# A change to a kernel

A Trainium2 kernel in raw Bass. Each change is traced through the code before it is run; then its result is given, and at the end why.

## The kernel

This version passes the check below. Parts that the changes do not touch are left out, as marked.

~~~python
import concourse.bass as bass
from concourse import mybir
from contextlib import ExitStack
F32 = mybir.dt.float32
F32R = mybir.dt.float32r
BF16 = mybir.dt.bfloat16
I32 = mybir.dt.int32
U32 = mybir.dt.uint32
ALU = mybir.AluOpType
ACT = mybir.ActivationFunctionType
AX = mybir.AxisListType.X
BANKS = 8
EPS = 1e-5
def flamingo_kernel(nc: bass.Bass, t, out: bass.AP):
    B, TOK, C = t["x"].shape
    SK = t["ctx_1024"].shape[1]
    INNER = t["L0_xattn_w_q"].shape[1]
    DH = 64
    H = INNER // DH
    CH = INNER // 128
    N = B * TOK
    HALF = N // 2
    HB = B // 2
    KHALF = HB * SK
    SCALE0 = float(DH) ** -0.5
    SCALE1 = float(C) ** -0.5
    E = t["L0_ffn_w1"].shape[0]
# ... lines 28 to 32 left out
    HG = 4
    GROUPS = H // HG
    STEPS = B * GROUPS
    TILES = 2 * HALF // 128 + E - 1
    TG = 4
    TGROUPS = -(-TILES // TG)
    SLOTS = TILES * 128
    PAGES = HALF // 128
    RING = 3
    def group_tiles(g):
        return range(TG * g, min(TG * (g + 1), TILES))
    LT, LPV, LY = 3, 4, 7
    X0, X0N = "x", "x normed"
    schedule = []
    def expert_units(p):
        return [(1, p, e) for e in range(E)]
    def route_items(n, p):
        return [("logits", n, p), ("top", n, p), ("hot", n, p), ("weights", n, p), ("wT", n, p), ("b2", n, p)]
    def tile_items(lag=2):
        for j in range(TILES + lag):
            if j < TILES:
                if j % TG == TG - 2 and j // TG + 1 < TGROUPS:
                    schedule.append(("gT", j // TG + 1))
                schedule.append(("upt", j))
            if j >= lag:
                schedule.append(("dnt", j - lag))
    def norm_items(n, p):
        return [("stats", n, p), ("xhat", n, p), ("xT", n, p)]
    AHEAD = 6
    ahead_of_tiles = [(3, 0, E)] + [(3, 0, e) for e in range(AHEAD)]
    behind_tiles = [(3, 1, E)] + [(3, 0, e) for e in range(AHEAD, E)]
    units = expert_units(0) + expert_units(1) + ahead_of_tiles + behind_tiles
    unit_at = {unit: u for u, unit in enumerate(units)}
    chunks_of = {1: HC0, 3: HC1}
    def add_units(mine, between):
        rest = list(between)
        def some():
            if rest:
                schedule.extend(rest.pop(0))
# ... lines 72 to 79 left out
    def parts_of(unit):
        return [("part", *unit, i) for i in range(HB)]
    def add_second_units(mine, between, last, into_last):
        rest = list(between)
        summed = []
        def some():
            if rest:
                schedule.extend(rest.pop(0))
        for unit in mine:
            schedule.extend(("up", *unit, c) for c in range(0, HC1 // 2))
            if last is not None and last[0] == 1:
                schedule.append(("down", *last))
                last = None
            schedule.extend(summed)
            some()
            schedule.extend(("up", *unit, c) for c in range(HC1 // 2, HC1))
            some()
            if last is not None:
                schedule.extend(parts_of(last)[0:HB // 2])
                some()
                schedule.extend(parts_of(last)[HB // 2:])
                some()
                summed = [("down", *last)]
            last = unit
        schedule.extend(parts_of(last)[0:HB // 2])
        schedule.extend(summed)
        schedule.extend(into_last)
        schedule.extend(parts_of(last)[HB // 2:])
        schedule.append(("down", *last))
        return rest
    def one_by_one(items):
        return [[item] for item in items]
# ... lines 112 to 143 left out
    def with_gaps(items, after):
        return [part for item in items for part in ([[item], []] if item[0] in after else [[item]])]
# ... lines 146 to 159 left out
    rest = [[("stats", 2, 1)], sum(rest, []), [("xhat", 2, 1)], [("xT", 2, 1)], [("q1", 1)],
            [("s1", 1), ("s1exp", 1)], [("top", 3, 0), ("tau", 0)], [("hot", 3, 0), ("weights", 3, 0)], [("pT1", 1)],
            [("wT", 3, 0), ("o1", 1), ("stats", 3, 1)],
            [], [("xhat", 3, 1), ("b2", 3, 0)], [("xT", 3, 1)], [("r1", 1)],
            [("logits", 3, 1), ("lexp", 3, 1), ("xbias", 3, 1)], [("top", 3, 1), ("hot", 3, 1)], [],
            [("rank",), *scatters],
            [("tiles",)], [("pages",)], [("tau", 1)], [("weights", 3, 1)],
            [("wT", 3, 1), ("bias",)], [("b2", 3, 1)], [("yslots",)]]
    rest = add_second_units(ahead_of_tiles, rest, units[unit_at[ahead_of_tiles[0]] - 1], [("gT", 0)])
    for items in rest:
        schedule.extend(items)
    tile_items()
    schedule.append(("gather",))
    add_second_units(behind_tiles, [], None, [])
    schedule.insert(-1, ("comb",))
    def by_scalar(item):
        return item[0] == "v0" or item[2] == 1 or (item[0] == "q0" and item[1] % 2 == 1)
    def part_key(item):
        _, n, p, e, i = item
        return ("down2" if (n, p, e) == units[-1] and i >= HB // 2 else "down", n, p, e)
    fill_at = {}
    fills_of_bank = [0] * BANKS
    def plan(key, bank):
        fill_at[key] = (bank, fills_of_bank[bank])
        fills_of_bank[bank] += 1
    FILLS = ("ctxT", "cols", "v0", "k0", "xT", "q0", "logits", "wT", "b2", "k1", "v1", "q1", "s1", "pT1", "o1",
# ... lines 186 to 189 left out
    for item in schedule:
        if item[0] in FILLS and 0 <= step < STEPS + LY - 1:
# ... lines 192 to 194 left out
        elif item[0] in FILLS:
# ... lines 196 to 214 left out
    with ExitStack() as ctx:
        def sb(name, shape, dt=F32):
            return ctx.enter_context(nc.sbuf_tensor(f"{name}_sb", shape, dt))
        def sem(name):
            return ctx.enter_context(nc.semaphore(name))
        bank = [ctx.enter_context(nc.psum_tensor(f"bank{i}", [128, 512], F32)) for i in range(BANKS)]
        bank_full = [sem(f"bank_full{i}") for i in range(BANKS)]
        bank_read = [sem(f"bank_read{i}") for i in range(BANKS)]
        def ps(key):
            return bank[fill_at[key][0]]
        def full(key):
            return bank_full[fill_at[key][0]]
        def read(key):
            return bank_read[fill_at[key][0]]
        def wait_full(eng, key):
            b, n = fill_at[key]
            eng.wait_ge(bank_full[b], n + 1)
        def wait_read(eng, key):
            b, n = fill_at[key]
            eng.wait_ge(bank_read[b], n + 1)
        def open_bank(eng, key):
            b, n = fill_at[key]
            if n:
                eng.wait_ge(bank_read[b], n)
            return bank[b]
        x = sb("x", [128, B, C])
        ctx_tok = sb("ctx_tok", [SK, B, C])
        ctxT = sb("ctxT", [C, B * SK])
        xnT_hi, xnT_lo = sb("xnT_hi", [C, N], F32R), sb("xnT_lo", [C, N], F32R)
        xhat = sb("xhat", [128, B, C])
        xnT = sb("xnT", [C, N])
        w_q = sb("w_q", [C, INNER])
        w_kv = sb("w_kv", [C, 2 * INNER])
        w_out = sb("w_out", [128, CH, C])
        w1 = sb("w1", [C, E, HID0])
        w2 = sb("w2", [128, E, HC0, C])
# ... lines 251 to 254 left out
        wr2 = sb("wr2", [R1, E])
        b2_0 = sb("b2_0", [E, C])
        b2_1 = sb("b2_1", [E, C])
        ROW_B1, ROW_BE1, ROW_BS1 = 0, E * HC0, E * HC0 + E * HC1
        ROW_G = ROW_BS1 + HC1
        ROWS = ROW_G + 5
        col_rows_all = sb("col_rows", [128, 128])
        col_rows, zero_rows = col_rows_all[0:ROWS], col_rows_all[64:128]
        cols = sb("cols", [128, ROWS])
        GAMMA, BETA, BQ, BK, BR1 = range(ROW_G, ROW_G + 5)
        b_out_row = sb("b_out_row", [128, C])
        bv_row = sb("bv_row", [SK, C])
        bs2_row = sb("bs2_row", [128, C])
        gate_b_row = sb("gate_b_row", [128, E])
# ... lines 269 to 286 left out
        top_atf = sb("top_atf", [128, B, 8])
# ... lines 288 to 290 left out
        with ExitStack() as turn1:
            def sb1(name, shape, dt=F32):
                return turn1.enter_context(nc.sbuf_tensor(f"{name}_sb", shape, dt))
# ... lines 294 to 299 left out
        hot = sb("hot", [128, 2, B, E])
# ... lines 301 to 323 left out
        filled = sb("filled", [128, PAGES])
        sel = sb("sel", [128, HB + 1, E], BF16)
        more = sb("more", [128, E, PAGES])
        tiles_of = sb("tiles_of", [128, E])
        lowers = sb("lowers", [128, E, E])
        start_of = sb("start_of", [128, E])
        slot_of = sb("slot_of", [128, HB, E])
        slot_k = sb("slot_k", [128, 2, HB, E])
        slot_f = sb("slot_f", [128, 2, HB])
        slots = sb("slots", [128, 2, HB], I32)
        y_slots = sb("y_slots", [128, 2, HB], I32)
        y_slot_of = sb("y_slot_of", [128, HB, E])
        skipped = sb("skipped", [128, E])
        page_of = sb("page_of", [128, TILES], I32)
        page_f = sb("page_f", [128, TILES])
        past = sb("past", [128, TILES, E])
        tile_ef = sb("tile_ef", [128, TILES])
        tile_e = sb("tile_e", [128, TILES], I32)
# ... lines 342 to 352 left out
        def w1_tile(j):
            per = E * HID0 // HID1
            if j < per:
                return w1[:].rearrange("p e h -> p (e h)")[:, HID1 * j:HID1 * (j + 1)]
            if j < 2 * per:
                return w2[:].rearrange("p e k c -> p (e k c)")[:, HID1 * (j - per):HID1 * (j - per + 1)]
            return w1_after[:, HID1 * (j - 2 * per):HID1 * (j - 2 * per + 1)]
        x_rows = w_kv[:, 0:TILES * C].rearrange("p (j c) -> p j c", c=C)
        y_of = w_q[:, :].rearrange("p (k b c) -> p k b c", k=2, c=C)
        xsT = pT0_all[:].rearrange("p r h q -> p r (h q)")
        hT_t = p0_ring[:].rearrange("p r h k -> p (r h k)")[:, 0:RING * HC1 * 128] \
            .rearrange("p (r c q) -> p r c q", r=RING, q=128)
        xs_hbm = nc.dram_tensor("xs_hbm", (E * HALF, C), F32).ap()
        ys_hbm = nc.dram_tensor("ys_hbm", (SLOTS, C), F32).ap()
        pT0_in_w_q = w_q[0:SK, :].rearrange("p (r h q) -> p r h q", r=2, q=128)
        pT0 = [pT0_own[:, 0], pT0_own[:, 1], pT0_in_w_q[:, 0], pT0_in_w_q[:, 1]]
        split_turn = {0: 0, 1: 2, 3: 4}
        parts = {
            "w_v": (w_kv[:, INNER:], w_v_hi[:], w_v_lo[:]),
            "w_k": (w_kv[:, 0:INNER], w_k_hi[:], w_k_lo[:]),
# ... lines 373 to 401 left out
        router_in = sem("router_in")
        router_exp = sem("router_exp")
        weights_ready = sem("weights_ready")
        stored = sem("stored")
        w1_landed = [sem(f"w1_landed{j}") for j in range(TILES)]
        xs_landed = [sem(f"xs_landed{j}") for j in range(TILES)]
        ys_stored = sem("ys_stored")
        scattered = sem("scattered")
        gathered = [sem(f"gathered{i}") for i in range(HB)]
        tables_ready = sem("tables_ready")
        sel_ready = sem("sel_ready")
        tile_e_ready = sem("tile_e_ready")
        tile_e_map = sem("tile_e_map")
        tile_hot_ready = sem("tile_hot_ready")
        slots_ready = sem("slots_ready")
        y_slots_ready = sem("y_slots_ready")
        def split_cols(name, i):
            width = HID0 if name == "w1" else 512
            return slice(width * i, width * (i + 1))
        def half_of(p):
            if isinstance(p, tuple):
                return slice(*p)
            return slice(HB * p, HB * (p + 1))
        def bcast_rows(src, rows):
            return src.rearrange("(a n) -> a n", a=1).partition_broadcast(rows)
        block = ctx.enter_context(nc.Block())
        LOAD_COUNT = {"cols": 8, "rows": 4, "gates": 3, "router": 5, "wqkv1": 3, "we1": 2, "we2": 2}
        def wait_loaded(eng, name):
            eng.wait_ge(loaded[name], 16 * LOAD_COUNT.get(name, 1))
        row = lambda v: v.rearrange("(a n) -> a n", a=1)
        @block.sync
        def _(sp):
            def load(dst, src, name):
                sp.dma_start(dst, src).then_inc(loaded[name], 16)
            load(ctx_tok[:, 0:HB], t["ctx_1024"][0:HB].rearrange("b s c -> s b c"), "ctx_0")
            load(w_kv[:, INNER:], t["L0_xattn_w_kv"][:, INNER:], "w_v")
# ... lines 438 to 440 left out
            load(w_q[:], t["L0_xattn_w_q"], "w_q")
            sp.wait_ge(zeroed, 1)
            load(col_rows[ROW_B1:ROW_BE1, :], t["L0_ffn_b1"].rearrange("e (k p) -> (e k) p", p=128), "cols")
            load(col_rows[ROW_BE1:ROW_BS1, :], t["L1_ffn_be1"].rearrange("e (k p) -> (e k) p", p=128), "cols")
# ... lines 445 to 454 left out
            load(w_out[:], t["L0_xattn_w_out"].rearrange("(k p) c -> p k c", p=128), "w_out")
            load(w1[:], t["L0_ffn_w1"].rearrange("e c h -> c e h"), "w1")
            load(w2[:], t["L0_ffn_w2"].rearrange("e (k p) c -> p e k c", p=128), "w2")
            load(we2[:, 0:E], t["L1_ffn_We2"].rearrange("e (k p) c -> p e k c", p=128), "we2")
            load(we2[:, E], t["L1_ffn_Ws2"].rearrange("(k p) c -> p k c", p=128), "we2")
            load(xs_hbm.rearrange("(j s) c -> s j c", s=64),
                 zero_rows.unsqueeze(1).broadcast_to([64, E * HALF // 64, C]), "xs_clear")
            wait_full(sp, ("s0", STEPS - 1))
            wait_full(sp, ("o0", STEPS - 1))
            load(we1[:, 0, :], t["L1_ffn_Ws1"], "we1")
            load(we1[:, 1:], t["L1_ffn_We1"].rearrange("e c h -> c e h"), "we1")
            load(be1[:], t["L1_ffn_be1"], "be1")
            e_regs = [ctx.enter_context(sp.register(f"w1_of_tile{j}")) for j in range(TILES)]
            page_regs = [ctx.enter_context(sp.register(f"page_of_tile{j}")) for j in range(TILES)]
            sp.wait_ge(tile_e_ready, 1)
            sp.reg_load(e_regs, tile_e[0:1, :])
            sp.reg_load(page_regs, page_of[0:1, :])
            wait_read(sp, ("down", 1, 1, E - 1))
            def load_w1(js):
                for j in js:
                    e = sp.snap(e_regs[j], min_val=0, max_val=E - 1)
                    sp.dma_start(w1_tile(j), t["L1_ffn_We1"][bass.ds(e, 1), :, :].rearrange("a c h -> (a c) h")) \
                        .then_inc(w1_landed[j], 16)
            load_w1(range(0, TG))
            sp.wait_ge(scattered, 16 * 2 * HB)
            pages = xs_hbm.rearrange("(j s) c -> j s c", s=128)
            for g in range(TGROUPS):
                for j in group_tiles(g):
                    page = sp.snap(page_regs[j], min_val=0, max_val=E * PAGES - 1)
                    sp.dma_start(x_rows[:, j, :], pages[bass.ds(page, 1), :, :].rearrange("a s c -> (a s) c")) \
                        .then_inc(xs_landed[j], 16)
                load_w1(range(TG * (g + 1), min(TG * (g + 2), TILES)))
            for g in range(TGROUPS):
                js = group_tiles(g)
                wait_read(sp, ("dnt", js.stop - 1))
                wait_read(sp, ("dnt", js.stop - 2))
                sp.dma_start(ys_hbm[128 * js.start:128 * js.stop, :].rearrange("(j s) c -> s j c", s=128),
                             x_rows[:, js.start:js.stop, :]).then_inc(ys_stored, 16)
            for i, b in enumerate([*range(HB, B), *range(0, HB, 2)]):
                sp.wait_ge(x_ready, i + 1 if b >= HB else HB + b + 1)
                sp.dma_start(out[b], x[:, b, :]).then_inc(stored, 16)
            sp.wait_ge(stored, 16 * B)
        @block.gpsimd
        def _(pool):
            nc.gpsimd.memset(col_rows_all[:], 0.0).then_inc(zeroed, 1)
            nc.gpsimd.memset(ident[:], 0.0).then_inc(pool_chain, 1)
            pool.wait_ge(pool_chain, 1)
            nc.gpsimd.affine_select(out=ident[:], in_=ident[:], compare_op=ALU.not_equal, fill=1.0,
                                    base=0, pattern=[[-1, 128]], channel_multiplier=1).then_inc(ident_ready, 1)
            nc.gpsimd.memset(minus_half[:], -0.5).then_inc(consts_ready, 1)
            for e in range(E):
                nc.gpsimd.memset(iota_e[:, e:e + 1], float(e)).then_inc(consts_ready, 1)
            pool.wait_ge(consts_ready, E + 1)
            def load(dst, src, name):
                pool.dma_start(dst, src).then_inc(loaded[name], 16)
            late = [
                (bv_row[:], bcast_rows(t["L1_xattn_bv"], SK), "rows"),
# ... lines 512 to 524 left out
            for item in schedule:
                if item[0] == "split":
                    splits += 1
                    if item[1] != "w_v":
                        raw, hi, lo = parts[item[1]]
                        at = split_cols(*item[1:])
                        pool.wait_ge(hi_ready, splits)
                        nc.gpsimd.tensor_tensor(lo[:, at], raw[:, at], hi[:, at].bitcast(F32), ALU.subtract) \
                            .then_inc(lo_ready_pool, 1)
# ... lines 534 to 536 left out
                elif item[0] == "attend" and 0 <= item[1] - 1 < STEPS:
                    j = item[1] - 1
                    pool.wait_ge(recip_ready, j + 1)
                    nc.gpsimd.tensor_tensor(p0[j % 4], p0[j % 4], recip0[:, j % 2, :].unsqueeze(2)
                                            .broadcast_to([128, HG, SK]), ALU.mult).then_inc(probs_ready, 1)
                    if 8 <= j < len(late) + 4:
                        load(*late[j - 4])
                elif item[0] == "consts":
                    wait_full(pool, ("s0", STEPS - 1))
                    wait_full(pool, ("o0", STEPS - 1))
                    nc.gpsimd.memset(ones_m[:], 1.0).then_inc(pool_chain, 1)
                    nc.gpsimd.memset(lowers[:], 1.0).then_inc(pool_chain, 1)
                    pool.wait_ge(pool_chain, 3)
                    nc.gpsimd.affine_select(out=before_m[:], in_=ones_m[:], compare_op=ALU.is_gt, fill=0.0,
                                            base=0, pattern=[[1, 128]], channel_multiplier=-1) \
                        .then_inc(tables_ready, 1)
                    nc.gpsimd.affine_select(out=lower_e[:], in_=lowers[:], compare_op=ALU.is_gt, fill=0.0,
                                            base=0, pattern=[[1, E], [-1, E]], channel_multiplier=0) \
                        .then_inc(tables_ready, 1)
                    for j in range(TILES):
                        nc.gpsimd.memset(iota_j[:, j:j + 1], float(j)).then_inc(tables_ready, 1)
                    for m in range(PAGES):
                        nc.gpsimd.memset(filled[:, m:m + 1], 128.0 * m).then_inc(tables_ready, 1)
                    nc.gpsimd.memset(sel[:, HB, :], 0.0).then_inc(tables_ready, 1)
                elif item[0] == "scatter":
                    i = item[1]
                    if i == 0:
                        pool.wait_ge(slots_ready, 1)
                        pool.wait_ge(loaded["xs_clear"], 16)
                    else:
                        pool.wait_ge(scattered, 16 * 2 * i)
                    for k in range(2):
                        pool.indirect_dma_start(
                            out=xs_hbm, out_offset=bass.IndirectOffsetOnAxis(
                                ap=slots[:, k, i:i + 1].bitcast(U32), axis=0),
                            in_=xhat[:, HB + i, :], in_offset=None).then_inc(scattered, 16)
                elif item[0] == "gather":
                    pool.wait_ge(y_slots_ready, 1)
                    pool.wait_ge(ys_stored, 16 * TGROUPS)
                    for i in range(HB):
                        if i:
                            pool.wait_ge(gathered[i - 1], 16 * 2)
                        for k in range(2):
                            pool.indirect_dma_start(
                                out=y_of[:, k, i, :], out_offset=None, in_=ys_hbm,
                                in_offset=bass.IndirectOffsetOnAxis(
                                    ap=y_slots[:, k, i:i + 1].bitcast(U32), axis=0)).then_inc(gathered[i], 16)
                elif item[0] == "stats":
                    p = item[2]
                    bs = half_of(p)
                    norms += 1
                    pool.wait_ge(var_ready, norms)
                    nc.gpsimd.tensor_tensor(rstd[:, bs], veps[:, bs], minus_half[:, bs], ALU.pow) \
                        .then_inc(rstd_ready, 1)
        @block.scalar
        def _(act):
            def copy_out(key, dst, src):
                wait_full(act, key)
                nc.scalar.copy(dst, src).then_inc(read(key), 1)
            shifted = biases1 = 0
            gates_done = False
            for item in schedule:
                kind = item[0]
                if kind == "split":
# ... lines 601 to 603 left out
                    wait_loaded(act, name)
                    nc.scalar.copy(hi[:, at], raw[:, at]).then_inc(hi_ready, 1)
                elif kind == "v0":
                    _, b, p = item
# ... lines 608 to 615 left out
                elif kind == "q0" and by_scalar(item):
                    _, c, p = item
                    wait_full(act, item)
                    nc.scalar.mul(qT[:, c, HALF * p:HALF * (p + 1)], ps(item)[:, :], SCALE0).then_inc(read(item), 1)
                elif kind == "attend":
                    i = item[1]
# ... lines 622 to 665 left out
                elif kind == "up":
# ... lines 667 to 675 left out
                    nc.scalar.activation(hT[:, u % 2, c, :], ps(item)[:, :], ACT.Relu if n == 1 else ACT.Silu,
                                         bias=cols[:, col:col + 1]).then_inc(read(item), 1)
                elif kind == "upt":
                    j = item[1]
                    if j >= RING:
                        wait_full(act, ("dnt", j - RING))
                    if j == 0:
                        wait_read(act, ("bias",))
                    wait_full(act, item)
                    for c in range(HC1):
                        last = nc.scalar.activation(hT_t[:, j % RING, c, :], ps(item)[:, 128 * c:128 * (c + 1)],
                                                    ACT.Silu, bias=bias_t[:, c, j:j + 1])
                    last.then_inc(read(item), 1)
            for b in range(1, HB, 2):
                act.wait_ge(x_ready, HB + b + 1)
                act.dma_start(out[b], x[:, b, :]).then_inc(stored, 16)
        @block.vector
        def _(dve):
            chain = [0]
            def link(ins):
                chain[0] += 1
                ins.then_inc(dve_chain, 1)
                dve.wait_ge(dve_chain, chain[0])
            def copy_out(key, dst, src):
                wait_full(dve, key)
                nc.vector.tensor_copy(dst, src).then_inc(read(key), 1)
            def split_two(raw, hi, lo, signal):
                link(nc.vector.tensor_copy(hi, raw))
                nc.vector.tensor_tensor(lo, raw, hi.bitcast(F32), ALU.subtract).then_inc(signal, 1)
            def pick_slots(of, dst, signal):
                for k in range(2):
                    last = nc.vector.tensor_tensor(slot_k[:, k], hot[:, k, HB:B], of[:], ALU.mult)
                link(last)
                link(nc.vector.tensor_reduce(slot_f[:], slot_k[:], AX, ALU.add))
                nc.vector.tensor_copy(dst, slot_f[:]).then_inc(signal, 1)
            def attend(i):
                if i < STEPS:
                    key = ("s0", i)
                    s = ps(key)[:, 0:HG * SK].rearrange("p (h k) -> p h k", h=HG)
                    wait_full(dve, key)
                    if i % 2 and i >= 2:
                        wait_read(dve, ("s0", i - 2))
                    if i % 2:
                        nc.vector.tensor_reduce(negmax[:, 1, :], s, AX, ALU.max, negate=True).then_inc(bias0_ready, 1)
                    else:
                        link(nc.vector.tensor_reduce(negmax[:, 0, :], s, AX, ALU.max))
                        if i >= 4:
                            wait_full(dve, ("pT0", i - 4))
                        nc.vector.tensor_tensor(p0[i % 4], s, negmax[:, 0, :].unsqueeze(2)
                                                .broadcast_to([128, HG, SK]), ALU.subtract).then_inc(read(key), 1)
                j = i - 1
                if 0 <= j < STEPS:
                    if j % 2:
                        wait_read(dve, ("s0", j))
                    else:
                        dve.wait_ge(exps0_ready, j // 2 + 1)
                    link(nc.vector.tensor_reduce(sum0[:, j % 2, :], p0[j % 4], AX, ALU.add))
                    if j >= 2:
                        dve.wait_ge(probs_ready, j - 1)
                    nc.vector.reciprocal(recip0[:, j % 2, :], sum0[:, j % 2, :]).then_inc(recip_ready, 1)
                j = i - LY
                if 0 <= j < STEPS and j % GROUPS == GROUPS - 1:
                    b = j // GROUPS
                    key = ("y0", b)
                    wait_full(dve, key)
                    nc.vector.scalar_tensor_tensor(out=x[:, b, :], in0=ps(key)[:, 0:C], scalar=gA[:, 0:1],
                                                   in1=x[:, b, :], op0=ALU.mult, op1=ALU.add) \
                        .then_inc(read(key), 1)
                    wait_read(dve, key)
            norms = 0
# ... lines 746 to 749 left out
            for item in schedule:
# ... lines 751 to 825 left out
                elif kind == "logits":
# ... lines 827 to 830 left out
                    wait_full(dve, item)
                    nc.vector.tensor_tensor(logits[:, bs], lg, bias, ALU.add).then_inc(read(item), 1)
                    wait_read(dve, item)
                    link(nc.vector.tensor_reduce(small[:, bs], logits[:, bs], AX, ALU.max))
# ... lines 835 to 855 left out
                elif kind == "hot":
# ... lines 857 to 859 left out
                    for k in range(2):
                        last = nc.vector.tensor_tensor(
                            hot[:, k, bs], top_atf[:, bs, k:k + 1].broadcast_to([128, HB, E]),
                            iota_e[:].unsqueeze(1).broadcast_to([128, HB, E]), ALU.is_equal)
                    link(last)
                    if n == 3 and p == 1:
                        dve.wait_ge(tables_ready, 2 + TILES + PAGES + 1)
                        nc.vector.tensor_tensor(sel[:, 0:HB, :], hot[:, 0, bs], hot[:, 1, bs], ALU.add) \
                            .then_inc(sel_ready, 1)
                elif kind == "weights":
                    _, n, p = item
                    bs = half_of(p)
                    gate = tanhs[:, 2:3] if n == 1 else tanhs[:, 3:4]
# ... lines 873 to 885 left out
                    link(nc.vector.tensor_tensor(wts[:, bs], hotw[:, 0], hotw[:, 1], ALU.add))
                    nc.vector.tensor_scalar(wts[:, bs], wts[:, bs], gate, None, ALU.mult).then_inc(weights_ready, 1)
                    weight_sets += 1
                    dve.wait_ge(weights_ready, weight_sets)
                elif kind == "rank":
                    wait_full(dve, item)
                    link(nc.vector.scalar_tensor_tensor(
                        out=slot_of[:], in0=iota_e[:].unsqueeze(1).broadcast_to([128, HB, E]), scalar=float(HALF),
                        in1=ps(item)[:, 0:HB * E].rearrange("p (b e) -> p b e", e=E), op0=ALU.mult, op1=ALU.add))
                    pick_slots(slot_of, slots[:], slots_ready)
                elif kind == "tiles":
                    key = ("rank",)
                    ranks = ps(key)[:, 0:HB * E].rearrange("p (b e) -> p b e", e=E)
                    totals = ps(key)[:, HB * E:(HB + 1) * E]
                    link(nc.vector.tensor_tensor(more[:], totals.unsqueeze(2).broadcast_to([128, E, PAGES]),
                                                 filled[:].unsqueeze(1).broadcast_to([128, E, PAGES]), ALU.is_gt))
                    link(nc.vector.tensor_reduce(tiles_of[:], more[:], AX, ALU.add))
                    link(nc.vector.tensor_tensor(lowers[:], tiles_of[:].unsqueeze(1).broadcast_to([128, E, E]),
                                                 lower_e[:], ALU.mult))
                    link(nc.vector.tensor_reduce(start_of[:], lowers[:], AX, ALU.add))
                    nc.vector.scalar_tensor_tensor(
                        out=y_slot_of[:], in0=start_of[:].unsqueeze(1).broadcast_to([128, HB, E]), scalar=128.0,
                        in1=ranks, op0=ALU.mult, op1=ALU.add).then_inc(read(key), 1)
                    link(nc.vector.tensor_tensor(
                        past[:, :, 1:E], start_of[:, 1:E].unsqueeze(1).broadcast_to([128, TILES, E - 1]),
                        iota_j[:].unsqueeze(2).broadcast_to([128, TILES, E - 1]), ALU.is_le))
                    link(nc.vector.tensor_reduce(tile_ef[:], past[:, :, 1:E], AX, ALU.add))
                    nc.vector.tensor_copy(tile_e[:], tile_ef[:]).then_inc(tile_e_map, 1)
                elif kind == "pages":
                    key = ("rank",)
                    link(nc.vector.tensor_scalar(skipped[:], tiles_of[:], -1.0, float(PAGES), ALU.mult, ALU.add))
                    link(nc.vector.tensor_tensor(
                        past[:, :, 1:E], past[:, :, 1:E],
                        skipped[:, 0:E - 1].unsqueeze(1).broadcast_to([128, TILES, E - 1]), ALU.mult))
                    link(nc.vector.tensor_reduce(page_f[:], past[:, :, 1:E], AX, ALU.add))
                    link(nc.vector.tensor_tensor(page_f[:], page_f[:], iota_j[:], ALU.add))
                    dve.wait_ge(tile_e_map, 1)
                    nc.vector.tensor_scalar(page_of[:], page_f[:], float(E * PAGES - 1), None, ALU.min) \
                        .then_inc(tile_e_ready, 1)
                    link(nc.vector.tensor_tensor(lowers[:, 0, :], ident[:, 0:E], iota_e[:], ALU.mult))
                    link(nc.vector.tensor_reduce(iota_p[:], lowers[:, 0, :], AX, ALU.add))
                    nc.vector.tensor_scalar(tile_hot[:], tile_ef[0:E, :], iota_p[0:E, 0:1], None, ALU.is_equal) \
                        .then_inc(tile_hot_ready, 1)
                    wait_read(dve, key)
                elif kind == "yslots":
                    pick_slots(y_slot_of, y_slots[:], y_slots_ready)
                elif kind == "bias":
                    copy_out(item, bias_t[:].rearrange("p c j -> p (c j)"), ps(item)[:, 0:HC1 * TILES])
                elif kind == "gT":
                    g = item[1]
                    js = group_tiles(g)
                    if g >= 2:
                        wait_full(dve, ("upt", group_tiles(g - 2).stop - 1))
                    copy_out(item, xsT[:, g % 2, 0:128 * len(js)], ps(item)[:, 0:128 * len(js)])
                elif kind == "dnt":
                    copy_out(item, x_rows[:, item[1], :], ps(item)[:, 0:C])
                elif kind == "comb":
                    for i in range(HB):
                        b = HB + i
                        dve.wait_ge(gathered[i], 16 * 2)
                        for k in range(2):
                            last = nc.vector.scalar_tensor_tensor(out=x[:, b, :], in0=y_of[:, k, i, :],
# ... lines 948 to 955 left out
                elif kind == "b2":
                    xs = x[:, half_of(item[2]), :].rearrange("p b c -> p (b c)")
                    wait_full(dve, item)
                    nc.vector.tensor_tensor(xs, ps(item)[:, :], xs, ALU.add).then_inc(read(item), 1)
                    wait_read(dve, item)
                elif kind == "k1":
                    p = item[1]
                    wait_full(dve, item)
                    nc.vector.tensor_scalar(k1T[:, KHALF * p:KHALF * (p + 1)], ps(item)[:, 0:KHALF],
                                            cols[:, BK:BK + 1], None, ALU.add).then_inc(read(item), 1)
                elif kind == "v1":
                    wait_full(dve, item)
                    nc.vector.tensor_tensor(v1[:, half_of(item[1]), :],
                                            ps(item)[0:SK, :].rearrange("p (b c) -> p b c", c=C),
                                            bv_row[:].unsqueeze(1).broadcast_to([SK, HB, C]), ALU.add) \
                        .then_inc(read(item), 1)
                elif kind == "q1":
                    p = item[1]
# ... lines 974 to 1020 left out
            def attend(i):
                if i < STEPS and i % 2 == 0:
                    b, g = i // GROUPS, i % GROUPS
                    dst = [open_bank(pe, ("s0", i)), open_bank(pe, ("s0", i + 1))]
                    for j in range(HG):
                        c = (g // 2) * HG + j
                        if b % HB == 0:
                            wait_read(pe, ("q0", c, b // HB))
                            wait_read(pe, ("k0", c, b // HB))
                        for odd in range(2):
                            r0 = DH * odd
                            last = nc.tensor.matmul(dst[odd][:, SK * j:SK * (j + 1)],
                                                    qT[r0:r0 + DH, c, 128 * b:128 * (b + 1)],
                                                    kT[r0:r0 + DH, c, SK * b:SK * (b + 1)], start=True, stop=True)
                            if j == HG - 1:
                                last.then_inc(full(("s0", i + odd)), 1)
                m = i - LT
                if 0 <= m < STEPS:
                    key = ("pT0", m)
                    dst = open_bank(pe, key)
                    pe.wait_ge(probs_ready, m + 1)
                    for j in range(HG):
                        last = nc.tensor.transpose(dst[0:SK, 128 * j:128 * (j + 1)], p0[m % 4][:, j, :], ident[:])
                    last.then_inc(full(key), 1)
                m = i - LPV
                if 0 <= m < STEPS and m % 2:
                    key = ("o0", m)
                    b, half = m // GROUPS, (m % GROUPS) // 2
                    dst = open_bank(pe, key)
                    for k in range(2):
                        wait_read(pe, ("pT0", m - k))
                    if half == 0:
                        wait_read(pe, ("v0", b, 0))
                        wait_read(pe, ("v0", b, 1))
                    for j in range(HG):
                        for odd in range(2):
                            last = nc.tensor.matmul(dst[DH * odd:DH * (odd + 1), 128 * j:128 * (j + 1)],
                                                    v0[:, b, 2 * (half * HG + j) + odd, :],
                                                    pT0[(m - 1 + odd) % 4][:, j, :], start=True, stop=True)
                    last.then_inc(full(key), 1)
                m = i - LY
                if 0 <= m < STEPS and m % GROUPS == GROUPS - 1:
                    b = m // GROUPS
                    key = ("y0", b)
                    dst = open_bank(pe, key)
                    if b == 0:
                        wait_loaded(pe, "w_out")
                    wait_read(pe, ("o0", m))
                    wait_read(pe, ("o0", m - 2))
                    for c in range(CH):
                        last = nc.tensor.matmul(dst[:, 0:C], oT[:, b % 2, c, :], w_out[:, c, :],
                                                start=(c == 0), stop=(c == CH - 1))
                    last.then_inc(full(key), 1)
            seen = set()
            def first(name):
                if name not in seen:
                    seen.add(name)
                    wait_loaded(pe, name)
            def product(dst, lhsT, rhs, cols_l, cols_r):
                (lh, ll), (rh, rl) = lhsT, rhs
                nc.tensor.matmul(dst, lh[:, cols_l], rl[:, cols_r], start=True, stop=False)
                nc.tensor.matmul(dst, lh[:, cols_l], rh[:, cols_r], start=False, stop=False)
                return nc.tensor.matmul(dst, ll[:, cols_l], rh[:, cols_r], start=False, stop=True)
# ... lines 1084 to 1285 left out
_OUT = ((8, 128, 128), "float32")
def kernel(**inputs):
# ... lines 1288 to 1293 left out
    for name, value in inputs.items():
        a = _np.ascontiguousarray(value)
        arrays[f"in_{name}"] = a
        tensors[name] = nc.dram_tensor(f"in_{name}", a.shape, _mybir.dt.from_np(a.dtype),
                                       kind="ExternalInput").ap()
    out = nc.dram_tensor("out_0", _OUT[0], _mybir.dt.from_np(_np.dtype(_OUT[1])), kind="ExternalOutput").ap()
# ... lines 1300 to 1303 left out
~~~

## The check

Each version is built for the chip and then run in the instruction-level simulator with its race detector on. The run must end, and the outputs must be finite and agree with the reference within bounds. A version can fail by a data race, a semaphore race, a deadlock, NaN or inf, wrong values, a read of memory that it has not written, or a refusal by the build. The simulator fills memory that was never written with NaN and refuses most reads of bytes that still belong to an earlier tile. The race detector takes semaphore waits and drains, with what follows from them, as order. Queue order serves between TensorE's matmuls and transposes, except in the row-tile case below; on another engine it does not order a compute instruction's write after an earlier compute instruction's read, whatever the distance. It also counts as data races, when nothing orders them, two engines on one PSUM bank and 32-partition quadrant, reads included; two matmuls from different row tiles of one tiling mode into one bank and quadrant; and two Pool instructions in which different Q7 cores both read or both write the same 16 partitions, the cores being counted from each operand's start partition. A wait on an engine's compute instruction covers its earlier compute instructions. Most reads of SBUF or PSUM bytes last written under another tensor's name are refused, padding included.

## Change 1, to the kernel above

~~~diff
--- before.py
+++ after.py
@@ -39,6 +39,8 @@
     SLOTS = TILES * 128
     PAGES = HALF // 128
     RING = 3
+    CW = C + 2
+    YROWS = HALF + 1
     def group_tiles(g):
         return range(TG * g, min(TG * (g + 1), TILES))
     LT, LPV, LY = 3, 4, 7
@@ -58,7 +60,7 @@
                 schedule.append(("dnt", j - lag))
     def norm_items(n, p):
         return [("stats", n, p), ("xhat", n, p), ("xT", n, p)]
-    AHEAD = 6
+    AHEAD = 7
     ahead_of_tiles = [(3, 0, E)] + [(3, 0, e) for e in range(AHEAD)]
     behind_tiles = [(3, 1, E)] + [(3, 0, e) for e in range(AHEAD, E)]
     units = expert_units(0) + expert_units(1) + ahead_of_tiles + behind_tiles
@@ -164,12 +166,11 @@
             [("logits", 3, 1), ("lexp", 3, 1), ("xbias", 3, 1)], [("top", 3, 1), ("hot", 3, 1)], [],
             [("rank",), *scatters],
             [("tiles",)], [("pages",)], [("tau", 1)], [("weights", 3, 1)],
-            [("wT", 3, 1), ("bias",)], [("b2", 3, 1)], [("yslots",)]]
+            [("wT", 3, 1), ("bias",)], [("b2", 3, 1)]]
     rest = add_second_units(ahead_of_tiles, rest, units[unit_at[ahead_of_tiles[0]] - 1], [("gT", 0)])
     for items in rest:
         schedule.extend(items)
     tile_items()
-    schedule.append(("gather",))
     add_second_units(behind_tiles, [], None, [])
     schedule.insert(-1, ("comb",))
     def by_scalar(item):
@@ -241,7 +242,8 @@
         ctx_tok = sb("ctx_tok", [SK, B, C])
         ctxT = sb("ctxT", [C, B * SK])
         xnT_hi, xnT_lo = sb("xnT_hi", [C, N], F32R), sb("xnT_lo", [C, N], F32R)
-        xhat = sb("xhat", [128, B, C])
+        xhat_wide = sb("xhat", [128, B, CW])
+        xhat = xhat_wide[:, :, 0:C]
         xnT = sb("xnT", [C, N])
         w_q = sb("w_q", [C, INNER])
         w_kv = sb("w_kv", [C, 2 * INNER])
@@ -258,8 +260,8 @@
         ROW_B1, ROW_BE1, ROW_BS1 = 0, E * HC0, E * HC0 + E * HC1
         ROW_G = ROW_BS1 + HC1
         ROWS = ROW_G + 5
-        col_rows_all = sb("col_rows", [128, 128])
-        col_rows, zero_rows = col_rows_all[0:ROWS], col_rows_all[64:128]
+        col_rows_all = sb("col_rows", [128, CW])
+        col_rows, zero_rows = col_rows_all[0:ROWS, 0:128], col_rows_all[64:128]
         cols = sb("cols", [128, ROWS])
         GAMMA, BETA, BQ, BK, BR1 = range(ROW_G, ROW_G + 5)
         b_out_row = sb("b_out_row", [128, C])
@@ -331,8 +333,9 @@
         slot_k = sb("slot_k", [128, 2, HB, E])
         slot_f = sb("slot_f", [128, 2, HB])
         slots = sb("slots", [128, 2, HB], I32)
-        y_slots = sb("y_slots", [128, 2, HB], I32)
-        y_slot_of = sb("y_slot_of", [128, HB, E])
+        targets = sb("targets", [128, TILES], I32)
+        target_f = sb("target_f", [128, TILES])
+        second = sb("second", [128, TILES])
         skipped = sb("skipped", [128, E])
         page_of = sb("page_of", [128, TILES], I32)
         page_f = sb("page_f", [128, TILES])
@@ -357,13 +360,14 @@
             if j < 2 * per:
                 return w2[:].rearrange("p e k c -> p (e k c)")[:, HID1 * (j - per):HID1 * (j - per + 1)]
             return w1_after[:, HID1 * (j - 2 * per):HID1 * (j - 2 * per + 1)]
-        x_rows = w_kv[:, 0:TILES * C].rearrange("p (j c) -> p j c", c=C)
+        x_rows_wide = w_kv[:, 0:TILES * CW].rearrange("p (j c) -> p j c", c=CW)
+        x_rows = x_rows_wide[:, :, 0:C]
         y_of = w_q[:, :].rearrange("p (k b c) -> p k b c", k=2, c=C)
         xsT = pT0_all[:].rearrange("p r h q -> p r (h q)")
         hT_t = p0_ring[:].rearrange("p r h k -> p (r h k)")[:, 0:RING * HC1 * 128] \
             .rearrange("p (r c q) -> p r c q", r=RING, q=128)
-        xs_hbm = nc.dram_tensor("xs_hbm", (E * HALF, C), F32).ap()
-        ys_hbm = nc.dram_tensor("ys_hbm", (SLOTS, C), F32).ap()
+        xs_hbm = nc.dram_tensor("xs_hbm", (E * HALF, CW), F32).ap()
+        ys_hbm = nc.dram_tensor("ys_hbm", (2 * YROWS, C), F32).ap()
         pT0_in_w_q = w_q[0:SK, :].rearrange("p (r h q) -> p r h q", r=2, q=128)
         pT0 = [pT0_own[:, 0], pT0_own[:, 1], pT0_in_w_q[:, 0], pT0_in_w_q[:, 1]]
         split_turn = {0: 0, 1: 2, 3: 4}
@@ -405,7 +409,6 @@
         stored = sem("stored")
         w1_landed = [sem(f"w1_landed{j}") for j in range(TILES)]
         xs_landed = [sem(f"xs_landed{j}") for j in range(TILES)]
-        ys_stored = sem("ys_stored")
         scattered = sem("scattered")
         gathered = [sem(f"gathered{i}") for i in range(HB)]
         tables_ready = sem("tables_ready")
@@ -414,7 +417,8 @@
         tile_e_map = sem("tile_e_map")
         tile_hot_ready = sem("tile_hot_ready")
         slots_ready = sem("slots_ready")
-        y_slots_ready = sem("y_slots_ready")
+        targets_ready = sem("targets_ready")
+        returned = sem("returned")
         def split_cols(name, i):
             width = HID0 if name == "w1" else 512
             return slice(width * i, width * (i + 1))
@@ -458,7 +462,7 @@
             load(we2[:, 0:E], t["L1_ffn_We2"].rearrange("e (k p) c -> p e k c", p=128), "we2")
             load(we2[:, E], t["L1_ffn_Ws2"].rearrange("(k p) c -> p k c", p=128), "we2")
             load(xs_hbm.rearrange("(j s) c -> s j c", s=64),
-                 zero_rows.unsqueeze(1).broadcast_to([64, E * HALF // 64, C]), "xs_clear")
+                 zero_rows.unsqueeze(1).broadcast_to([64, E * HALF // 64, CW]), "xs_clear")
             wait_full(sp, ("s0", STEPS - 1))
             wait_full(sp, ("o0", STEPS - 1))
             load(we1[:, 0, :], t["L1_ffn_Ws1"], "we1")
@@ -481,15 +485,14 @@
             for g in range(TGROUPS):
                 for j in group_tiles(g):
                     page = sp.snap(page_regs[j], min_val=0, max_val=E * PAGES - 1)
-                    sp.dma_start(x_rows[:, j, :], pages[bass.ds(page, 1), :, :].rearrange("a s c -> (a s) c")) \
+                    sp.dma_start(x_rows_wide[:, j, :], pages[bass.ds(page, 1), :, :].rearrange("a s c -> (a s) c")) \
                         .then_inc(xs_landed[j], 16)
                 load_w1(range(TG * (g + 1), min(TG * (g + 2), TILES)))
-            for g in range(TGROUPS):
-                js = group_tiles(g)
-                wait_read(sp, ("dnt", js.stop - 1))
-                wait_read(sp, ("dnt", js.stop - 2))
-                sp.dma_start(ys_hbm[128 * js.start:128 * js.stop, :].rearrange("(j s) c -> s j c", s=128),
-                             x_rows[:, js.start:js.stop, :]).then_inc(ys_stored, 16)
+            sp.wait_ge(returned, 16 * TILES)
+            for i in range(HB):
+                for k in range(2):
+                    at = YROWS * k + 1 + 128 * i
+                    sp.dma_start(y_of[:, k, i, :], ys_hbm[at:at + 128, :]).then_inc(gathered[i], 16)
             for i, b in enumerate([*range(HB, B), *range(0, HB, 2)]):
                 sp.wait_ge(x_ready, i + 1 if b >= HB else HB + b + 1)
                 sp.dma_start(out[b], x[:, b, :]).then_inc(stored, 16)
@@ -558,6 +561,9 @@
                     for m in range(PAGES):
                         nc.gpsimd.memset(filled[:, m:m + 1], 128.0 * m).then_inc(tables_ready, 1)
                     nc.gpsimd.memset(sel[:, HB, :], 0.0).then_inc(tables_ready, 1)
+                    for b in range(HB):
+                        nc.gpsimd.iota(xhat_wide[:, HB + b, C:C + 1], [[0, 1]], base=1 + 128 * b, channel_multiplier=1,
+                                       allow_small_or_imprecise_dtypes=True).then_inc(tables_ready, 1)
                 elif item[0] == "scatter":
                     i = item[1]
                     if i == 0:
@@ -569,18 +575,15 @@
                         pool.indirect_dma_start(
                             out=xs_hbm, out_offset=bass.IndirectOffsetOnAxis(
                                 ap=slots[:, k, i:i + 1].bitcast(U32), axis=0),
-                            in_=xhat[:, HB + i, :], in_offset=None).then_inc(scattered, 16)
-                elif item[0] == "gather":
-                    pool.wait_ge(y_slots_ready, 1)
-                    pool.wait_ge(ys_stored, 16 * TGROUPS)
-                    for i in range(HB):
-                        if i:
-                            pool.wait_ge(gathered[i - 1], 16 * 2)
-                        for k in range(2):
-                            pool.indirect_dma_start(
-                                out=y_of[:, k, i, :], out_offset=None, in_=ys_hbm,
-                                in_offset=bass.IndirectOffsetOnAxis(
-                                    ap=y_slots[:, k, i:i + 1].bitcast(U32), axis=0)).then_inc(gathered[i], 16)
+                            in_=xhat_wide[:, HB + i, :], in_offset=None).then_inc(scattered, 16)
+                elif item[0] == "dnt":
+                    j = item[1]
+                    pool.wait_ge(targets_ready, j // TG + 1)
+                    wait_read(pool, item)
+                    pool.indirect_dma_start(
+                        out=ys_hbm, out_offset=bass.IndirectOffsetOnAxis(
+                            ap=targets[:, j:j + 1].bitcast(U32), axis=0),
+                        in_=x_rows[:, j, :], in_offset=None).then_inc(returned, 16)
                 elif item[0] == "stats":
                     p = item[2]
                     bs = half_of(p)
@@ -702,12 +705,6 @@
             def split_two(raw, hi, lo, signal):
                 link(nc.vector.tensor_copy(hi, raw))
                 nc.vector.tensor_tensor(lo, raw, hi.bitcast(F32), ALU.subtract).then_inc(signal, 1)
-            def pick_slots(of, dst, signal):
-                for k in range(2):
-                    last = nc.vector.tensor_tensor(slot_k[:, k], hot[:, k, HB:B], of[:], ALU.mult)
-                link(last)
-                link(nc.vector.tensor_reduce(slot_f[:], slot_k[:], AX, ALU.add))
-                nc.vector.tensor_copy(dst, slot_f[:]).then_inc(signal, 1)
             def attend(i):
                 if i < STEPS:
                     key = ("s0", i)
@@ -863,7 +860,8 @@
                             iota_e[:].unsqueeze(1).broadcast_to([128, HB, E]), ALU.is_equal)
                     link(last)
                     if n == 3 and p == 1:
-                        dve.wait_ge(tables_ready, 2 + TILES + PAGES + 1)
+                        dve.wait_ge(tables_ready, 2 + TILES + PAGES + 1 + HB)
+                        link(nc.vector.tensor_copy(xhat_wide[:, bs, C + 1:CW], top_atf[:, bs, 1:2]))
                         nc.vector.tensor_tensor(sel[:, 0:HB, :], hot[:, 0, bs], hot[:, 1, bs], ALU.add) \
                             .then_inc(sel_ready, 1)
                 elif kind == "weights":
@@ -892,27 +890,28 @@
                     link(nc.vector.scalar_tensor_tensor(
                         out=slot_of[:], in0=iota_e[:].unsqueeze(1).broadcast_to([128, HB, E]), scalar=float(HALF),
                         in1=ps(item)[:, 0:HB * E].rearrange("p (b e) -> p b e", e=E), op0=ALU.mult, op1=ALU.add))
-                    pick_slots(slot_of, slots[:], slots_ready)
+                    for k in range(2):
+                        last = nc.vector.tensor_tensor(slot_k[:, k], hot[:, k, HB:B], slot_of[:], ALU.mult)
+                    link(last)
+                    link(nc.vector.tensor_reduce(slot_f[:], slot_k[:], AX, ALU.add))
+                    nc.vector.tensor_copy(slots[:], slot_f[:]).then_inc(slots_ready, 1)
                 elif kind == "tiles":
                     key = ("rank",)
-                    ranks = ps(key)[:, 0:HB * E].rearrange("p (b e) -> p b e", e=E)
                     totals = ps(key)[:, HB * E:(HB + 1) * E]
-                    link(nc.vector.tensor_tensor(more[:], totals.unsqueeze(2).broadcast_to([128, E, PAGES]),
-                                                 filled[:].unsqueeze(1).broadcast_to([128, E, PAGES]), ALU.is_gt))
+                    nc.vector.tensor_tensor(more[:], totals.unsqueeze(2).broadcast_to([128, E, PAGES]),
+                                            filled[:].unsqueeze(1).broadcast_to([128, E, PAGES]), ALU.is_gt) \
+                        .then_inc(read(key), 1)
+                    wait_read(dve, key)
                     link(nc.vector.tensor_reduce(tiles_of[:], more[:], AX, ALU.add))
                     link(nc.vector.tensor_tensor(lowers[:], tiles_of[:].unsqueeze(1).broadcast_to([128, E, E]),
                                                  lower_e[:], ALU.mult))
                     link(nc.vector.tensor_reduce(start_of[:], lowers[:], AX, ALU.add))
-                    nc.vector.scalar_tensor_tensor(
-                        out=y_slot_of[:], in0=start_of[:].unsqueeze(1).broadcast_to([128, HB, E]), scalar=128.0,
-                        in1=ranks, op0=ALU.mult, op1=ALU.add).then_inc(read(key), 1)
                     link(nc.vector.tensor_tensor(
                         past[:, :, 1:E], start_of[:, 1:E].unsqueeze(1).broadcast_to([128, TILES, E - 1]),
                         iota_j[:].unsqueeze(2).broadcast_to([128, TILES, E - 1]), ALU.is_le))
                     link(nc.vector.tensor_reduce(tile_ef[:], past[:, :, 1:E], AX, ALU.add))
                     nc.vector.tensor_copy(tile_e[:], tile_ef[:]).then_inc(tile_e_map, 1)
                 elif kind == "pages":
-                    key = ("rank",)
                     link(nc.vector.tensor_scalar(skipped[:], tiles_of[:], -1.0, float(PAGES), ALU.mult, ALU.add))
                     link(nc.vector.tensor_tensor(
                         past[:, :, 1:E], past[:, :, 1:E],
@@ -926,9 +925,6 @@
                     link(nc.vector.tensor_reduce(iota_p[:], lowers[:, 0, :], AX, ALU.add))
                     nc.vector.tensor_scalar(tile_hot[:], tile_ef[0:E, :], iota_p[0:E, 0:1], None, ALU.is_equal) \
                         .then_inc(tile_hot_ready, 1)
-                    wait_read(dve, key)
-                elif kind == "yslots":
-                    pick_slots(y_slot_of, y_slots[:], y_slots_ready)
                 elif kind == "bias":
                     copy_out(item, bias_t[:].rearrange("p c j -> p (c j)"), ps(item)[:, 0:HC1 * TILES])
                 elif kind == "gT":
@@ -937,6 +933,13 @@
                     if g >= 2:
                         wait_full(dve, ("upt", group_tiles(g - 2).stop - 1))
                     copy_out(item, xsT[:, g % 2, 0:128 * len(js)], ps(item)[:, 0:128 * len(js)])
+                    at = slice(js.start, js.stop)
+                    for j in js:
+                        dve.wait_ge(xs_landed[j], 16)
+                    link(nc.vector.tensor_tensor(second[:, at], x_rows_wide[:, at, C + 1], tile_ef[:, at], ALU.is_equal))
+                    link(nc.vector.scalar_tensor_tensor(out=target_f[:, at], in0=second[:, at], scalar=float(YROWS),
+                                                        in1=x_rows_wide[:, at, C], op0=ALU.mult, op1=ALU.add))
+                    nc.vector.tensor_copy(targets[:, at], target_f[:, at]).then_inc(targets_ready, 1)
                 elif kind == "dnt":
                     copy_out(item, x_rows[:, item[1], :], ps(item)[:, 0:C])
                 elif kind == "comb":
~~~

### Trace

1. The diff in order.
 - Constants `CW = C + 2`, `YROWS = HALF + 1`; `AHEAD` goes from 6 to 7.
 - Schedule: `yslots` and `gather` items are gone.
 - `xhat` becomes a view of `xhat_wide` [128, B, CW]; `col_rows_all` is [128, CW].
 - `targets`, `target_f`, `second` replace `y_slots`, `y_slot_of`.
 - `x_rows` becomes a view of `x_rows_wide` over `w_kv`; `xs_hbm` rows are CW wide; `ys_hbm` has 2*YROWS rows.
 - Semaphores: `ys_stored` and `y_slots_ready` out, `targets_ready` and `returned` in.
 - SP: wide clear, wide page loads, store loop removed, eight plain loads into `y_of`.
 - Pool: HB iotas, wide scatters, one indirect scatter per `dnt` into `ys_hbm`.
 - DVE: copy of the second expert index, bank release of `rank` moved to `more`, target arithmetic in `gT`.

2. Sizes. `_OUT` gives B = 8, TOK = 128, C = 128, so HALF = 512, HB = 4, PAGES = 4. The view `y_of` with k=2, b=4, c=128 makes INNER = 1024, so `w_kv` is 2048 wide. E is not printed; `top_atf` carries eight values, so E = 8 is the likely case. Then TILES = 8 + 7 = 15, TGROUPS = 4, groups of 4, 4, 4, 3. The wide rows need 15*130 = 1950 columns, within 2048. `xhat` grows by 64 bytes a partition, and the other growth is small.

3. Does `AHEAD` = 7 leave `tiles` after `gT 0`? The `ahead_of_tiles` list has 8 units, and with a preceding unit each calls `some()` four times, 32 calls. The shown `rest` has 24 entries. All are placed before `into_last`, so `tiles` precedes `gT 0`. `behind_tiles` becomes (3,1,8), (3,0,7). `down` of (3,1,8) is in `summed`, emitted before the last two parts; `comb` is inserted before the final `down`. The p=1 shared sum still precedes `comb`. The bank planning lines are partly left out.

4. Extra columns of `xhat_wide`. Pool writes column 128 with iota, `base=1 + 128 * b`, last value 1+384+127 = 512, exact in fp32. These add HB = 4 increments, and DVE waits `2 + TILES + PAGES + 1 + HB`, the new total. DVE then writes column 129 from `top_atf[:, bs, 1:2]` under `link`. The scatter waits `slots_ready`, which DVE signals later, so both columns have landed. Writes through `xhat` stop at column 127. Uses of `xhat` in left-out lines cannot be checked.

5. Clear. `memset(col_rows_all[:], 0.0)` covers 130 columns, and SP waits `zeroed` before loads. `zero_rows` is partitions 64 to 127, the destination is 64 by 64 by 130 elements, matching E*HALF = 4096 rows. Empty slots therefore hold 0 in both added columns. This closes for initialisation and shape.

6. Page loads. Each page is 128 rows of 130, and `x_rows_wide[:, j, :]` is 130 contiguous. SP waits `scattered` 128 = 16*2*4 first. Columns 1920 to 1949 are newly overwritten; the shown uses of `w_kv` end with the projections, long before the scatters.

7. Target arithmetic. For group 0, DVE waits `xs_landed[0..3]`, compares column 129 with `tile_ef`, then computes second*513 + column 128. `link` orders each dependent step. For group 3, `at` is 12:15. Signals give `targets_ready` = g+1, and Pool waits `j // TG + 1`: j=0 needs 1, j=7 needs 2, j=14 needs 4. A real row of token q in image i goes to 1+128i+q, plus 513 when the tile's expert is its second choice. Rows 1..512 and 514..1025 are all covered, and 1026 rows suffice. The dnt copy touches columns 0 to 127 only and Pool waits `wait_read(pool, item)` before its DMA reads it.

8. Return loads. SP waits `returned` 16*15 = 240, the sum of all increments, so completion is full. `at` for k=1, i=3 is 513+1+384 = 898, ending at 1026. Each `gathered[i]` gets 32, the `comb` wait. `w_q` was last used in attention, ordered through `scattered`. Pool has no later work that DVE needs before dnt, so no circular wait appears.

9. Bank release of `rank`. The `rank` item reads ranks under `link`; `more` is now the last reader and increments `read(key)`. The removed `y_slot_of` was the only later reader, and `wait_read` follows at once. `slot_k` has the same arithmetic as the deleted helper.

10. Where do empty slots go? Column 128 is 0, so the target is 0, or 513 when `tile_ef` is 0 (0 equals the cleared second index). There are 15*128 = 1920 scattered rows but at most 1024 real token pairs, so at least 896 padding rows. At most 512 rows fit tiles of expert 0, with the rest at row 0. With any ordinary spread, several tiles contain padding and write row 0. Trailing tiles, whose `tile_ef` is 7, consist of cleared rows and also write row 0, unless clamping reaches a full page 31. Values there are never loaded: SP reads from row 1 and row 514. The Trainium skill's DMA page wants indices unique within one DMA, and says that among repeated indices in one scatter one write lands; for the values this is harmless in a discarded row.

11. Are those writes ordered across DMAs? Before DMA j, Pool executes `pool.wait_ge(targets_ready, j // TG + 1)` and `wait_read(pool, item)`. Both are DVE signals. Neither says that DMA j-1 has landed; only `returned` says so, and it is waited on once, by SP, at 240. The DMA page states that two DMAs on one engine or queue are not ordered, and that the completion semaphore orders them. Thus DMA 13 and DMA 14, for example, both write row 0 of `ys_hbm` with no order between them.

12. Does the passing scatter excuse it? There, k=0 and k=1 of one i are also unordered into `xs_hbm`, but a token's two experts differ and ranks are unique, so their rows are disjoint. Across i, `wait_ge(scattered, 16 * 2 * i)` supplies order. That code establishes that a whole-tensor overlap is not reported, yet says nothing about two DMAs writing one same row. Whether actual indirect rows are tracked is the remaining uncertainty.

13. Weighing. Values, counts and initialisation agree, and no deadlock is found. The one fault met is the write-after-write on the discard rows of `ys_hbm`, present on any ordinary routing although numerically harmless. The forecast is a data race in DRAM, with a pass possible if indirect destinations are not compared row by row.

Verdict before the run: it fails with a data race (chance of passing: 45 in 100).

### Result

The version failed with a data race.

~~~text
RaceCondition: Single-core race (core 0)
WRITE(ys_hbm) without proper synchronization with prior op WRITE(ys_hbm) that updates returned to 16, but this WRITE only waited on returned >= 0. Both are SDMA packets (numbered per (queue, engine) ring, over the whole run, in the order their producers registered them): prior is packets on SWDGE queue 0 (qPoolDynamic) engines 0,1,2,3,4,5,6,7,8,9,10,11,12,13,14,15 (#20 on engine 0); current is packets on SWDGE queue 0 (qPoolDynamic) engines 13,14,15 (#24 on engine 0): the two DMAs spray these bytes over their engines differently (or the simulator does not know which engine moves which byte of  [cut]
Prior Instruction I-541 :  PL DMACopy out=[dt.float32@ys_hbm_set:[[128, 1026], [1, 128]]] in=[dt.float32@w_kv_sb_set:[[2048, 128], [1, 128]], dt.uint32@targets_sb_set:[[15, 128], [1, 1]], R[Pool_last_index_539]] queue=qPoolDynamic mode=Copy oob_is_err=True cce_op=AluOpType.bypass single_packet=False ant_dge_precooked=False  update:S[returned]+=16
Current Instruction I-561 :  PL DMACopy out=[dt.float32@ys_hbm_set:[[128, 1026], [1, 128]]] in=[dt.float32@w_kv_sb_set+520:[[2048, 128], [1, 128]], dt.uint32@targets_sb_set+4:[[15, 128], [1, 1]], R[Pool_last_index_559]] queue=qPoolDynamic mode=Copy oob_is_err=True cce_op=AluOpType.bypass single_packet=False ant_dge_precooked=False  update:S[returned]+=16
~~~

## Trying a fix

Step 11 found this. Prior I-541 is DMA 0; current I-561, at `w_kv_sb_set+520` (4*130 fp32) and `targets_sb_set+4`, is DMA 4. It waited only on `returned >= 0`, where completion of DMA 0 means 16. The repair makes scatter j await 16 * j.

~~~diff
--- before.py
+++ after.py
@@ -580,4 +580,6 @@
                     j = item[1]
                     pool.wait_ge(targets_ready, j // TG + 1)
+                    if j:
+                        pool.wait_ge(returned, 16 * j)
                     wait_read(pool, item)
                     pool.indirect_dma_start(
~~~

Before scatter j only j scatters have been issued, so `returned >= 16 * j` means that each has landed; the SP total of 16 * TILES is unchanged. The wait depends on no later instruction, so it adds no cycle, and no space. Left open are repeated discard rows inside one DMA, and the later loads into `y_of` and the `comb` item, which the first race may have hidden. A pass is likely. Chance of passing: 86 in 100.

The patched version passed the check.

The run confirms that ordering the scatters removes the reported race and that no second fault shows in the simulator; the patched version was not run on a chip. It is a cure: each scatter waits for all earlier ones. It gives up the overlap between scatters, disjoint rows included. Repeated discard rows inside one DMA remain and are never loaded. The target arithmetic in `gT` would be another place to mend.

## Why change 1 failed

The deciding rule, from the Trainium skill's DMA page, is that one queue does not order two DMAs' writes of the same bytes; here nothing else did, and a wait on the first one's completion semaphore would. Before the change the plain stores wrote disjoint row ranges of `ys_hbm`, so they needed no order among themselves.

On a chip rows 0 and 513 are never loaded (`at` covers 1..512 and 514..1025), so the colliding writes would spoil nothing.

The trace in hindsight. The forecast was right, though at 45 in 100 it was held with little confidence. Steps 10 and 11 decided it. One count in step 3 is false: the first of the 8 units follows (1, 1, E - 1), so `add_second_units` schedules its `down`, sets `last = None` and calls `some()` only twice. That makes 2 + 7*4 = 30 calls, not 32; the step's conclusion stands, since 30 still exceeds the 24 entries. Recounted: 15*128 = 1920, less 1024 is 896; 15*130 = 1950; 898 to 1026; 16*15 = 240.

The result bears on step 12's doubt: two unordered indirect scatters into one tensor were reported here, while the kernel's own k=0 and k=1 scatters, whose rows are disjoint, pass without a wait between them. It also confirms TILES = 15, the 2048-wide `w_kv` and the 1026 rows. The reported pair is tiles 0 and 4, earlier than step 11's example of DMAs 13 and 14, which the failing run did not report. The message does not print the row that this pair shares. By the target arithmetic, tiles 0 and 4 share row 0 only when expert 0 has no token and both have padding. If expert 0 has tokens, tile 0 is expert 0's and its padding goes to row 513, while tile 4 belongs to another expert, with padding at row 0. That a shared discard row set off this report is therefore inferred. What the two runs show is the missing order between the scatters. Step 2 guessed E = 8; steps 3, 4 and 8 rested partly on left-out planning, `xhat` and attention lines. The patched version keeps the shared discard rows and passes, so the missing order was the fault, not the routing arithmetic.

To carry over. When indirect scatters replace plain stores, compute the target of every padding slot, cleared rows included: two scatters with neither a wait on the first one's completion semaphore nor other order between them need disjoint rows, even for rows that nobody reads.
